# A change to a kernel

A Trainium2 kernel in raw Bass for eight cores. Each change is traced through the code before it is run; then its result is given, and at the end why.

## The inputs

From the reference program:

~~~python
kernel_name = 'mk_sandwich_d1_jaxref_4096_e2ca48'
def setup_inputs(seed: int = 0):
    np.random.seed(seed)
    _w = jnp.asarray
    def _L0_attn_setup():
        import jax, jax.numpy as jnp
        import numpy as np
        H = 4096
        D = H // 4
        key = jax.random.key(seed)
        k1, k2, k3, k4, k5 = jax.random.split(key, 5)
        x = jax.random.normal(k1, (4, 4096, H), dtype=jnp.float32)
        s_in = 1.0 / np.sqrt(H)
        Wqkv = jax.random.normal(k2, (H, 3 * D), dtype=jnp.float32) * s_in
        bqkv = jax.random.normal(k3, (3 * D,), dtype=jnp.float32) * 0.01
        Wo = jax.random.normal(k4, (D, H), dtype=jnp.float32) * (1.0 / np.sqrt(D))
        bo = jax.random.normal(k5, (H,), dtype=jnp.float32) * 0.01
        return {'x': x, 'Wqkv': Wqkv, 'bqkv': bqkv, 'Wo': Wo, 'bo': bo}
    _L0_attn_in = _L0_attn_setup()
    def _L0_ffn_setup():
        import jax, jax.numpy as jnp
        import numpy as np
        HID, INT, LAT, NE, K = (4096, 8192, 2048, 8, 2)
        LN_EPS = 1e-05
        def _layernorm(x, gamma, beta):
            mu = jnp.mean(x, axis=-1, keepdims=True)
            var = jnp.var(x, axis=-1, keepdims=True)
            return (x - mu) * jax.lax.rsqrt(var + LN_EPS) * gamma + beta
        key = jax.random.key(seed)
        ks = jax.random.split(key, 8)
        s = lambda d: 1.0 / np.sqrt(d)
        return {'hidden_states': jax.random.normal(ks[0], (4, 2048, HID), jnp.float32), 'gate_w': jax.random.normal(ks[1], (HID, NE), jnp.float32) * s(HID), 'up_w': jax.random.normal(ks[2], (HID, INT), jnp.float32) * s(HID), 'down_w': jax.random.normal(ks[3], (INT, HID), jnp.float32) * s(INT), 'fc1_w': jax.random.normal(ks[4], (HID, LAT), jnp.float32) * s(HID), 'fc2_w': jax.random.normal(ks[5], (LAT, HID), jnp.float32) * s(LAT), 'expert_w': jax.random.normal(ks[6], (LAT, LAT), jnp.float32), 'ln_gamma': jnp.ones((HID,), jnp.float32), 'ln_beta': jnp.zeros((HID,), jnp.float32)}
    _L0_ffn_in = _L0_ffn_setup()
    _d = {
        "L0_attn_x": _L0_attn_in["x"],
        "L0_attn_Wqkv": _L0_attn_in["Wqkv"],
        "L0_attn_bqkv": _L0_attn_in["bqkv"],
        "L0_attn_Wo": _L0_attn_in["Wo"],
        "L0_attn_bo": _L0_attn_in["bo"],
        "L0_ffn_gate_w": _L0_ffn_in["gate_w"],
        "L0_ffn_up_w": _L0_ffn_in["up_w"],
        "L0_ffn_down_w": _L0_ffn_in["down_w"],
        "L0_ffn_fc1_w": _L0_ffn_in["fc1_w"],
        "L0_ffn_fc2_w": _L0_ffn_in["fc2_w"],
        "L0_ffn_expert_w": _L0_ffn_in["expert_w"],
        "L0_ffn_ln_gamma": _L0_ffn_in["ln_gamma"],
        "L0_ffn_ln_beta": _L0_ffn_in["ln_beta"],
    }
    _x0 = _d["L0_attn_x"]
    _d["L0_attn_x"] = jax.random.normal(jax.random.fold_in(jax.random.key(seed), 1), (4, 2048, 4096), dtype=_x0.dtype)
    del _x0
    return _d
~~~

## The kernel

This version passes the check below. Parts that the changes do not touch are left out, as marked.

~~~python
import contextlib
import numpy as np
import ml_dtypes
import concourse.bass as bass
import concourse.mybir as mybir
F32 = mybir.dt.float32
BF16 = mybir.dt.bfloat16
AF = mybir.ActivationFunctionType
ALU = mybir.AluOpType
AX = mybir.AxisListType
B, S, H = 4, 2048, 4096
TOK = 1024
D = 1024
EPS = 1e-5
INT = 8192
LAT = 2048
NE = 8
KB = 1024
DGE = 4096
BASE = 4224
bf16 = ml_dtypes.bfloat16
XORD = (2, 3, 0, 1)
def o_koth(dc, b):
    if dc < 4:
        return 4 * (b - 2) + dc
    return 2 * dc + (b - 2)
def o_voth(j, b, tc):
    return 16 + 8 * j + 4 * (b - 2) + tc
def o_q(dc, b):
    return 48 + 2 * dc + b
def o_kown(dc, b):
    return 64 + 2 * dc + b
def o_vown(j, b, tc):
    return 80 + 8 * j + 4 * b + tc
def is_v(o):
    return 16 <= o < 48 or o >= 80
def n_kq(o):
    if o < 16:
        return o + 1
    if o < 48:
        return 16
    return 16 + o - 47 if o < 80 else 48
def n_v(o):
    if o < 48:
        return o - 15
    return 32 if o < 80 else 32 + o - 79
def f_fc1(lc, h):
    return lc + 2 * h if lc < 2 else 2 * lc + h
RING = (192, 176, 184, 200, 64)
F_EX, F_UA, F_UB = 32, 64, 128
T_EX, T_UA, T_DA, T_UB, T_DB, T_END = 16, 24, 56, 104, 136, 160
def ring_slot(n):
    if n == 0:
        return 0
    if n < 3:
        return 4 + n
    if n >= T_DB:
        return (n - T_DB) % 4
    return (n - 2) % 5
def prev_tile(n):
    return max(m for m in range(n) if ring_slot(m) == ring_slot(n))
def ring_count(n):
    return 16 * sum(1 for m in range(n + 1) if ring_slot(m) == ring_slot(n))
def build_program():
    nc = bass.Bass("TRN2", target_bir_lowering=False, dynamic_dma_scratch_size=DGE)
    def din(name, shape, dt=F32):
        return nc.dram_tensor(name, shape, dt, kind="ExternalInput")
    xb = din("xb", [4, 128, 32, 512])
    xn = din("xn", [8, 128, H])
    Wq = din("Wq", [8, 128, 32, 128])
    Wk = din("Wk", [8, 128, 32, 128])
    Wv = din("Wv", [8, 128, 16, 256])
    Wo = din("Wo", [8, 128, 8, 512])
    Wf1 = din("Wf1", [16, 128, 32, 128])
    Wex = din("Wex", [8, 128, 2, 16, 128])
    Wup = din("Wup", [64, 128, 32, 128])
    Wf2 = din("Wf2", [8, 2, 128, 8, 512])
    WdA = din("WdA", [8, 4, 128, 8, 512])
    WdB = din("WdB", [8, 2, 128, 8, 512])
    WdB2 = din("WdB2", [8, 128, 6, 512])
    WdC = din("WdC", [10, 128, H])
    Wg = din("Wg", [128, 32, NE])
    cst = din("cst", [128, 17])
    bo_d = din("bo_d", [1, H])
    gam_d = din("gam_d", [1, H])
    bet_d = din("bet_d", [1, H])
    ones_bf = din("ones_bf", [128, 128], BF16)
    ident_bf = din("ident_bf", [128, 128], BF16)
    ident_f = din("ident_f", [128, 128])
    ones_f = din("ones_f", [128, 128])
    out_d = nc.dram_tensor("out", [8, 128, H], F32, kind="ExternalOutput")
    y_d = nc.dram_tensor("y_d", [8, 128, H], F32, kind="Internal")
    pa_d = nc.dram_tensor("pa_d", [8, 128, H], F32, kind="Internal")
    pb_d = nc.dram_tensor("pb_d", [8, 128, H], F32, kind="Internal")
    es = contextlib.ExitStack()
    def at(name, shape, dt, off):
        return nc.alloc_sbuf_tensor_at(name, shape, dt, offset=BASE + int(off))
    Ko = at("Ko", [128, 8, TOK], BF16, 0)
    Vo = at("Vo", [128, 8, D], BF16, 16 * KB)
    Kn = at("Kn", [128, 8, TOK], BF16, 32 * KB)
    Vn = at("Vn", [128, 8, D], BF16, 48 * KB)
    qb = at("qb", [128, 8, TOK], BF16, 64 * KB)
    XOFF = {2: 80, 3: 112, 0: 144, 1: 176}
    xc = {b: at(f"xc{b}", [128, 32, 512], BF16, XOFF[b] * KB) for b in range(4)}
    w1 = [at(f"w1_{s}", [128, 4096], BF16, (32 + 8 * s) * KB) for s in range(5)]
    wa = [at(f"wa_{s}", [128, 4096], BF16, (80 + 8 * s) * KB) for s in range(4)]
    m_rep = at("m_rep", [128, 512], F32, 72 * KB)
    t_rep = at("t_rep", [128, 512], F32, 74 * KB)
    sq = [at(f"sq{s}", [128, 2, 512], BF16, (76 + 2 * s) * KB) for s in range(2)]
    qst = [at(f"qst{s}", [128, 512], F32, (112 + 2 * s) * KB) for s in range(2)]
    PT = [at(f"PT{h}", [128, 16, 512], BF16, (144 + 16 * h) * KB) for h in range(2)]
    Pb = [at(f"Pb{s}", [128, 2048], BF16, (176 + 4 * s) * KB) for s in range(2)]
    ao = [at(f"ao{h}", [128, 8, 512], BF16, (192 + 8 * h) * KB) for h in range(2)]
    wo = [at(f"wo{f}", [128, 8, 512], BF16, ((112 + 8 * f) if f < 4 else (80 + 8 * (f - 4))) * KB)
          for f in range(8)]
    xs = [at(f"xs{s}", [128, H], F32, (144 + 16 * s) * KB) for s in range(2)]
    bo_rep = at("bo_rep", [128, H], F32, 176 * KB)
    ob = [at(f"ob{s}", [128, H], BF16, (64 + 8 * s) * KB) for s in range(2)]
    hid = [at(f"hid{h}", [128, 32, 512], BF16, 32 * h * KB) for h in range(2)]
    wf = [at(f"wf{s}", [128, 4096], BF16, RING[s] * KB) for s in range(5)]
    wf += [at(f"wf{5 + s}", [128, 4096], BF16, (144 + 8 * s) * KB) for s in range(2)]
    lat = at("lat", [128, 16, TOK], BF16, 80 * KB)
    moe = at("moe", [128, 16, TOK], BF16, 144 * KB)
    hb = at("hb", [128, 32, TOK], BF16, 80 * KB)
    sta = [at(f"sta{s}", [128, 512], F32, (72 + 2 * s) * KB) for s in range(4)]
    stb = [at(f"stb{s}", [128, 512], F32, (64 + 2 * s) * KB) for s in range(8)]
    wc = [at(f"wc{k}", [128, H], BF16, (8 * k if k < 6 else 144 + 8 * (k - 6)) * KB) for k in range(10)]
    pt = [at(f"pt{s}", [128, H], F32, o * KB) for s, o in enumerate((80, 96, 64))]
    gam = at("gam", [128, H], F32, 176 * KB)
    bet = at("bet", [128, H], F32, 192 * KB)
    yb = at("yb", [128, H], F32, 48 * KB)
    junk2 = [at(f"junk2_{k}", [128, 2048], BF16, (112 + 8 * k) * KB) for k in range(2)]
    MISC = 208 * KB
    r_rep = [at(f"r_rep{b}", [128, 512], F32, MISC + 2 * KB * b) for b in range(4)]
    s_rep = at("s_rep", [128, TOK], F32, MISC)
    rl = [at(f"rl{s}", [128, 512], BF16, MISC + 4 * KB + KB * s) for s in range(2)]
    junk = [at(f"junk{k}", [128, 1024], BF16, MISC + (4 + 2 * k) * KB) for k in range(2)]
    mo = [MISC + 8 * KB]
    def small(name, shape, dt=F32):
        n = int(np.prod(shape[1:])) * (4 if dt == F32 else 2)
        o = mo[0]
        mo[0] += (n + 31) // 32 * 32
        return at(name, shape, dt, o)
    onb = small("onb", [128, 128], BF16)
    idb = small("idb", [128, 128], BF16)
    idf = small("idf", [128, 128])
    gw = small("gw", [128, 32, NE], BF16)
    cs = small("cs", [128, 17])
    rcol = small("rcol", [128, 16])
    mx4 = small("mx4", [128, 2, 4])
    nmx = small("nmx", [128, 2])
    ncol = small("ncol", [128, 2])
    rsum = small("rsum", [128, 2])
    rrec = small("rrec", [128, 2])
    so = small("so", [128, 8, 8])
    so2 = small("so2", [128, 8, 4])
    ysum = small("ysum", [128, 8, 2])
    vyq = small("vyq", [128, 8, 4])
    c1 = small("c1", [128, 8, 10])
    cy = small("cy", [128, 8])
    epse = small("epse", [128, 8])
    vy = small("vy", [128, 8])
    mx8 = small("mx8", [128, 8, 8])
    scol = small("scol", [128, 8])
    sv1 = at("sv1", [128, 8, 8], F32, 117 * KB)
    sv2 = at("sv2", [128, 8, 4], F32, 117 * KB + 256)
    zs1 = at("zs1", [128, 8, 2], F32, 117 * KB + 384)
    zs2 = at("zs2", [128, 8, 2], F32, 117 * KB + 448)
    onf = small("onf", [128, 128])
    c2 = at("c2", [128, 8, 16], F32, 116 * KB)
    assert BASE + mo[0] <= nc.sbuf_usable_end, mo[0]
    bqc, bvc, epsc = cs[:, 0:8], cs[:, 8:16], cs[:, 16:17]
    psp = es.enter_context(nc.psum_tensor("psp", [128, 8, 512], F32))
    def psb(bank):
        return psp[:, bank].bitcast(BF16).rearrange("p (a b) -> p a b", b=128)
    def sem(name):
        return es.enter_context(nc.semaphore(name))
    s_cst, s_gw = sem("s_cst"), sem("s_gw")
    x_ld = [sem(f"x_ld{b}") for b in range(4)]
    x2_ld = [sem(f"x2_ld{p}") for p in range(4)]
    w1_ld = [sem(f"w1_ld{s}") for s in range(5)]
    wa_ld = [sem(f"wa_ld{s}") for s in range(4)]
    wo_ld = [sem(f"wo_ld{f}") for f in range(8)]
    wf_ld = [sem(f"wf_ld{s}") for s in range(7)]
    wc_ld = sem("wc_ld")
    sq_rdy, sq_use, st_sum, st_var, st_sd = (sem(n) for n in ("sq_rdy", "sq_use", "st_sum", "st_var", "st_sd"))
    xc_rdy, r_rdy, rc_mm, rc_cp = (sem(n) for n in ("xc_rdy", "r_rdy", "rc_mm", "rc_cp"))
    qkv_mm, kq_ev, q_b, v_ev = (sem(n) for n in ("qkv_mm", "kq_ev", "q_b", "v_ev"))
    s_mm, s_max, p_exp, p_nrm, t_mm, pt_ev, pv_mm, pv_ev = (
        sem(n) for n in ("s_mm", "s_max", "p_exp", "p_nrm", "t_mm", "pt_ev", "pv_mm", "pv_ev"))
    bo_ld = sem("bo_ld")
    xs_ld = [sem(f"xs_ld{s}") for s in range(2)]
    y_st = [sem(f"y_st{s}") for s in range(2)]
    o_mm, o_ev, o_sq, o_var, o_sd, yh, h_bias, h_tok, vy_sq, ht_mm, ht_ev = (
        sem(n) for n in ("o_mm", "o_ev", "o_sq", "o_var", "o_sd", "yh", "h_bias", "h_tok", "vy_sq", "ht_mm", "ht_ev"))
    f_mm, lat_ev, moe_ev, rl_ev, h_ev = (sem(n) for n in ("f_mm", "lat_ev", "moe_ev", "rl_ev", "h_ev"))
    g_mm, g_top, sr_mm, sr_cp = (sem(n) for n in ("g_mm", "g_top", "sr_mm", "sr_cp"))
    wt_used, dn_mm, pa_ev, pb_ev, vv_ev = (sem(n) for n in ("wt_used", "dn_mm", "pa_ev", "pb_ev", "vv_ev"))
    pa_st = [sem(f"pa_st{s}") for s in range(4)]
    pa_ld = [sem(f"pa_ld{s}") for s in range(8)]
    pb_st = [sem(f"pb_st{s}") for s in range(8)]
    pt_ld = [sem(f"pt_ld{s}") for s in range(3)]
    g_ld, b_ld, yb_ld = sem("g_ld"), sem("b_ld"), sem("yb_ld")
    v_sq, v_var, v_sd, z_rdy, z_sq, z_var, z_sd, z_c, w_rdy, o_add = (
        sem(n) for n in ("v_sq", "v_var", "v_sd", "z_rdy", "z_sq", "z_var", "z_sd", "z_c", "w_rdy", "o_add"))
    o_st = [sem(f"o_st{s}") for s in range(3)]
    s_onf, sq_add, own_sum, own_mm = (sem(n) for n in ("s_onf", "sq_add", "own_sum", "own_mm"))
    def tokens(tc):
        return slice((tc % 4) * 128, (tc % 4) * 128 + 128)
    def pool(g):
        def load_x(b, p):
            return g.dma_start(xc[b][:, 8 * p:8 * p + 8], xb[b, :, 8 * p:8 * p + 8])
        def load_w1(n):
            if n >= 5:
                m = n - 5
                last = o_koth(m, 3) if m < 8 else o_voth((m - 8) // 2, 3, 3)
                g.wait_ge(qkv_mm, last + 1)
            src = Wk[n].rearrange("p a b -> p (a b)") if n < 8 else Wv[n - 8].rearrange("p a b -> p (a b)")
            g.dma_start(w1[n % 5][:], src).then_inc(w1_ld[n % 5], 16)
        for p in range(4):
            load_x(2, p).then_inc(x2_ld[p], 16)
        g.dma_start(gw[:], Wg[:]).then_inc(s_gw, 16)
        for n in range(4):
            load_w1(n)
        for p in range(4):
            load_x(3, p).then_inc(x_ld[3], 16)
        load_w1(4)
        load_w1(5)
        for p in range(4):
            load_x(0, p).then_inc(x_ld[0], 16)
        for n in range(6, 10):
            load_w1(n)
        for p in range(4):
            load_x(1, p).then_inc(x_ld[1], 16)
        for n in range(10, 16):
            load_w1(n)
        for n in range(8):
            s = (1, 2, 3, 0)[n % 4]
            if n < 4:
                m = (11, 12, 13, 15)[n]
                g.wait_ge(qkv_mm, o_voth((m - 8) // 2, 3, 3) + 1)
            else:
                g.wait_ge(qkv_mm, o_q(n - 4, 1) + 1)
            g.dma_start(w1[s][:], Wq[n].rearrange("p a b -> p (a b)")).then_inc(w1_ld[s], 16)
        for n in range(16):
            if n == 0:
                g.wait_ge(qkv_mm, o_voth(3, 2, 3) + 1)
            if n == 4:
                g.wait_ge(q_b, 16)
                for f in range(4):
                    g.dma_start(wo[f][:], Wo[f]).then_inc(wo_ld[f], 16)
            if n >= 4:
                m = n - 4
                g.wait_ge(qkv_mm, (o_kown(m, 1) if m < 8 else o_vown((m - 8) // 2, 1, 3)) + 1)
            src = Wk[n].rearrange("p a b -> p (a b)") if n < 8 else Wv[n - 8].rearrange("p a b -> p (a b)")
            g.dma_start(wa[n % 4][:], src).then_inc(wa_ld[n % 4], 16)
        for f in range(4, 8):
            g.wait_ge(qkv_mm, o_vown(2 + (f - 4) // 2, 1, 3) + 1)
            g.dma_start(wo[f][:], Wo[f]).then_inc(wo_ld[f], 16)
        def free_slot(n):
            if n == 0:
                g.wait_ge(o_mm, 32)
            elif n < 3:
                g.wait_ge(y_st[0], 64)
                g.wait_ge(vy_sq, 28)
            elif n < 5:
                g.wait_ge(o_ev, 64)
            elif n == 5:
                g.wait_ge(o_mm, 64)
            elif n == 6:
                g.wait_ge(ht_mm, 28)
            else:
                m = prev_tile(n)
                if m < T_EX:
                    g.wait_ge(f_mm, f_fc1(m, 1) + 1)
                elif m < T_UA:
                    g.wait_ge(f_mm, F_EX + 4 * (m - T_EX) + 4)
                elif m < T_DA:
                    g.wait_ge(f_mm, F_UA + 2 * (m - T_UA) + 2)
                elif m < T_UB:
                    fb, t = divmod(m - T_DA, 6)
                    if t < 5:
                        g.wait_ge(wt_used, 5 * fb + t + 1)
                    else:
                        g.wait_ge(dn_mm, 8 * fb + 8)
                elif m < T_DB:
                    g.wait_ge(f_mm, F_UB + 2 * (m - T_UB) + 2)
                else:
                    fb, t = divmod(m - T_DB, 3)
                    if t < 2:
                        g.wait_ge(wt_used, 40 + 2 * fb + t + 1)
                    else:
                        g.wait_ge(dn_mm, 64 + 8 * fb + 8)
        for n in range(T_END):
            free_slot(n)
            s = ring_slot(n)
            dst = wf[s][:]
            if n < T_EX:
                src = Wf1[n].rearrange("p a b -> p (a b)")
            elif n < T_UA:
                src = Wex[n - T_EX].rearrange("p a b c -> p (a b c)")
            elif n < T_DA:
                src = Wup[n - T_UA].rearrange("p a b -> p (a b)")
            elif n < T_UB:
                fb, t = divmod(n - T_DA, 6)
                src = (Wf2[fb, t] if t < 2 else WdA[fb, t - 2]).rearrange("p a b -> p (a b)")
            elif n < T_DB:
                src = Wup[32 + n - T_UB].rearrange("p a b -> p (a b)")
            else:
                fb, t = divmod(n - T_DB, 3)
                src = (WdB[fb, t] if t < 2 else WdB2[fb]).rearrange("p a b -> p (a b)")
                if t == 2:
                    dst = wf[s][:, 0:3072]
            g.dma_start(dst, src).then_inc(wf_ld[s], 16)
            if n < T_DB and n >= T_UB and (n - T_UB) % 6 == 5 and n < T_UB + 24:
                k = 6 + (n - T_UB) // 6
                g.wait_ge(dn_mm, 64)
                g.dma_start(wc[k][:], WdC[k]).then_inc(wc_ld, 16)
            if n >= T_DB and (n - T_DB) % 3 == 2 and 1 <= (n - T_DB) // 3 <= 6:
                k = (n - T_DB) // 3 - 1
                g.wait_ge(f_mm, F_UB + 64)
                g.dma_start(wc[k][:], WdC[k]).then_inc(wc_ld, 16)
    def pe(t):
        def bank_of(o):
            if o >= 4:
                if is_v(o - 4):
                    t.wait_ge(v_ev, n_v(o - 4))
                else:
                    t.wait_ge(kq_ev, n_kq(o - 4))
            return 4 + o % 4
        def kq_group(o, w, x, first_bi=None):
            bank = bank_of(o)
            for c in range(32):
                if first_bi is not None and c % 4 == 0:
                    t.wait_ge(xc_rdy, 8 * first_bi + c // 4 + 1)
                mm = t.matmul(psp[:, bank], w[:, 128 * c:128 * c + 128], x[:, c],
                              start=(c == 0), stop=(c == 31))
            mm.then_inc(qkv_mm, 1)
        def v_group(o, wlo, whi, x, tc):
            bank = bank_of(o)
            for c in range(32):
                w = wlo if c < 16 else whi
                cc = c % 16
                mm = t.matmul(psp[:, bank, 0:256], x[:, c, 128 * tc:128 * tc + 128],
                              w[:, 256 * cc:256 * cc + 256], start=(c == 0), stop=(c == 31))
            mm.then_inc(qkv_mm, 1)
        def stats(bi, b):
            if bi > 0:
                t.wait_ge(st_var, bi)
                t.wait_ge(x_ld[b], 64)
            for p in range(4):
                if bi == 0:
                    t.wait_ge(x2_ld[p], 16)
                for c in range(8 * p, 8 * p + 8):
                    mm = t.matmul(psp[:, 0], onb[:], xc[b][:, c], start=(c == 0), stop=(c == 31))
                if p == 3:
                    mm.then_inc(st_sum, 1)
                for e in range(4 * p, 4 * p + 4):
                    t.wait_ge(sq_rdy, 16 * bi + e + 1)
                    t.matmul(psp[:, 1], onb[:], sq[e % 2][:, 0], start=(e == 0), stop=False)
                    t.matmul(psp[:, 1], onb[:], sq[e % 2][:, 1], start=False,
                             stop=(e == 15)).then_inc(sq_use, 1)
        def own_stats(bi):
            t.wait_ge(st_var, bi)
            t.wait_ge(own_sum, bi - 1)
            t.matmul(psp[:, 0], onf[:], m_rep[:], start=True, stop=True)
            t.matmul(psp[:, 1], onf[:], t_rep[:], start=True, stop=True).then_inc(own_mm, 1)
        def r_columns(blocks, n_rdy):
            t.wait_ge(r_rdy, n_rdy)
            for k, b in enumerate(blocks):
                for q in range(4):
                    mm = t.matmul(psp[:, 2, 4 * k + q:4 * k + q + 1], r_rep[b][0:1, 128 * q:128 * q + 128],
                                  idf[0:1, 0:1], start=True, stop=True)
            mm.then_inc(rc_mm, 1)
        t.wait_ge(s_cst, 64)
        stats(0, 2)
        for dc in range(4):
            t.wait_ge(w1_ld[dc], 16)
            kq_group(o_koth(dc, 2), w1[dc], xc[2], 0 if dc == 0 else None)
        stats(1, 3)
        for dc in range(4):
# ... lines 382 to 388 left out
        for j in range(4):
# ... lines 390 to 392 left out
            for b in (2, 3):
                for tc in range(4):
                    v_group(o_voth(j, b, tc), w1[n0 % 5], w1[n1 % 5], xc[b], tc)
                if j == 0 and b == 3:
                    own_stats(2)
                if j == 3 and b == 2:
                    own_stats(3)
        for dc in range(8):
# ... lines 401 to 418 left out
        def scores(i):
# ... lines 420 to 428 left out
            for n, kg in enumerate((2, 3, 0, 1)):
                if i >= 2 and n == 2:
                    t.wait_ge(pt_ev, 2 * (i - 1))
                keys = (Kn if kg < 2 else Ko)
# ... lines 433 to 437 left out
        def transposes(i):
            base = 4 * (i % 2)
            t.wait_ge(p_nrm, i + 1)
            for g2 in range(2):
                dst = psb(base + g2)
                for j in range(8):
                    kc = 8 * g2 + j
                    mm = t.transpose(dst[:, j], Pb[i % 2][:, 128 * kc:128 * kc + 128], idb[:])
                mm.then_inc(t_mm, 1)
        def pv(h):
            for dc in range(8):
                n = 8 * h + dc
                if n >= 4:
                    t.wait_ge(pv_ev, n - 3)
                for kc in range(16):
                    src = Vn[:, kc] if kc < 8 else Vo[:, kc - 8]
                    mm = t.matmul(psp[:, n % 4], src[:, 128 * dc:128 * dc + 128], PT[h][:, kc],
                                  start=(kc == 0), stop=(kc == 15))
                mm.then_inc(pv_mm, 1)
# ... lines 457 to 480 left out
        def hid_t(i):
            for p in range(4):
                n = 4 * i + p
                t.wait_ge(h_tok, n + 1)
                if n >= 2:
                    t.wait_ge(ht_ev, n - 1)
                dst = psb(6 + n % 2)
                for j in range(8):
                    c = 8 * p + j
                    mm = t.transpose(dst[:, j], ob[i % 2][:, 128 * c:128 * c + 128], idb[:])
                mm.then_inc(ht_mm, 1)
# ... lines 492 to 495 left out
        def fgroup(f, w, nk, x, h):
            for c in range(nk):
                mm = t.matmul(psp[:, f % 4], w[:, 128 * c:128 * c + 128],
                              x[:, c] if nk == 32 else x[:, c, 512 * h:512 * h + 512],
                              start=(c == 0), stop=(c == nk - 1))
            mm.then_inc(f_mm, 1)
        def wait_tile(n):
            t.wait_ge(wf_ld[ring_slot(n)], ring_count(n))
        def fc1(lc, h):
            f = f_fc1(lc, h)
            if f < 4:
                t.wait_ge(o_ev, 64)
            else:
                t.wait_ge(lat_ev, f - 3)
            wait_tile(lc)
            fgroup(f, wf[ring_slot(lc)], 32, hid[h], h)
# ... lines 512 to 535 left out
        for mc in range(16):
            n = T_EX + mc // 2
            wait_tile(n)
            for h in range(2):
                f = F_EX + 2 * mc + h
                if mc == 0 and h == 0:
                    t.wait_ge(lat_ev, 32)
                if f >= F_EX + 4:
                    t.wait_ge(moe_ev, f - F_EX - 3)
                fgroup(f, wf[ring_slot(n)][:, 2048 * (mc % 2):2048 * (mc % 2) + 2048], 16, lat, h)
        def up(half):
            f0 = F_UA if half == 0 else F_UB
            for ic in range(32):
                n = (T_UA if half == 0 else T_UB) + ic
# ... lines 550 to 561 left out
        def down_tile(n, kcs, tile_k0, is_start, is_stop, free):
            wait_tile(n)
            w = wf[ring_slot(n)]
            for tc in range(8):
                if is_start:
                    free(tc)
                for k, (src, c) in enumerate(kcs):
                    mm = t.matmul(psp[:, tc], src[:, c, 128 * tc:128 * tc + 128],
                                  w[:, 512 * k:512 * k + 512],
                                  start=(is_start and k == 0), stop=(is_stop and k == len(kcs) - 1))
                if is_stop:
                    mm.then_inc(dn_mm, 1)
# ... lines 574 to 577 left out
        for fb in range(8):
            def free_a(tc):
                if fb == 0:
                    if tc < 4:
                        t.wait_ge(rl_ev, 61 + tc)
                    elif tc == 4:
                        t.wait_ge(g_top, 1)
                    else:
                        t.wait_ge(sr_cp, 1)
                else:
                    t.wait_ge(pa_ev, 8 * (fb - 1) + tc + 1)
# ... lines 589 to 593 left out
        for fb in range(8):
            def free_b(tc):
                if fb == 0:
                    if tc < 4:
                        t.wait_ge(rl_ev, 125 + tc)
                    else:
                        t.wait_ge(pa_ev, 57 + tc)
                else:
                    t.wait_ge(pb_ev, 8 * (fb - 1) + tc + 1)
            for q in range(3):
                kcs = [(hb, 8 * q + k) for k in range(8 if q < 2 else 6)]
                down_tile(T_DB + 3 * fb + q, kcs, 0, q == 0, q == 2, free_b)
        t.wait_ge(wc_ld, 160)
        for tc in range(8):
            for fb in range(8):
                if tc == 0:
                    t.wait_ge(pb_ev, 57 + fb)
                else:
                    t.wait_ge(vv_ev, 8 * (tc - 1) + fb + 1)
# ... lines 613 to 616 left out
    def dve(v):
# ... lines 618 to 633 left out
        def kq_evict(o, dst, b):
            v.wait_ge(qkv_mm, o + 1)
            v.tensor_mul(dst, psp[:, 4 + o % 4], r_rep[b][:]).then_inc(kq_ev, 1)
        def own_sums(b, u):
            v.wait_ge(x_ld[b], 64)
            v.wait_ge(r_rdy, 2 + b)
            f = slice(256 * u, 256 * u + 256)
            v.reduce_sum(m_rep[:, f], xc[b][:, :, f].rearrange("p c t -> p t c"), axis=AX.X)
# ... lines 642 to 708 left out
        def row_max(i):
            base = 4 * (i % 2)
            for n, kg in enumerate((2, 3, 0, 1)):
                v.wait_ge(s_mm, 4 * i + n + 1)
                v.reduce_max(mx4[:, i % 2, kg:kg + 1], psp[:, base + kg], axis=AX.X)
            v.drain()
            v.reduce_max(nmx[:, i % 2:i % 2 + 1], mx4[:, i % 2], axis=AX.X, negate=True)
            v.drain()
            if i >= 2:
                v.wait_ge(p_exp, i - 1)
            v.tensor_scalar_mul(ncol[:, i % 2:i % 2 + 1], nmx[:, i % 2:i % 2 + 1], 1.0 / 32.0).then_inc(s_max, 1)
        def normalise(i):
            s = i % 2
            v.wait_ge(p_exp, i + 1)
            v.reciprocal(rrec[:, s:s + 1], rsum[:, s:s + 1])
            v.drain()
            v.tensor_scalar_mul(Pb[s][:], Pb[s][:], rrec[:, s:s + 1]).then_inc(p_nrm, 1)
        def pt_evict(i):
            base = 4 * (i % 2)
            for g2 in range(2):
                v.wait_ge(t_mm, 2 * i + g2 + 1)
                v.tensor_copy(PT[i // 4][:, 8 * g2:8 * g2 + 8, tokens(i)], psb(base + g2)).then_inc(pt_ev, 1)
# ... lines 731 to 737 left out
        def o_evict(i):
            if i >= 2:
                v.wait_ge(ht_mm, 4 * (i - 1))
            for f in range(8):
                g = 8 * i + f
                v.wait_ge(o_mm, g + 1)
                v.scalar_tensor_tensor(ob[i % 2][:, 512 * f:512 * f + 512], psp[:, g % 6], 1.0,
                                       bo_rep[:, 512 * f:512 * f + 512], ALU.mult, ALU.add,
                                       accum_out=so[:, i, f:f + 1]).then_inc(o_ev, 1)
        def ht_evict(i):
            for p in range(4):
                n = 4 * i + p
                v.wait_ge(ht_mm, n + 1)
                v.tensor_copy(hid[i // 4][:, 8 * p:8 * p + 8, tokens(i)], psb(6 + n % 2)).then_inc(ht_ev, 1)
        def col(i, k):
            return c1[:, i, k:k + 1]
        def y_row(i):
# ... lines 755 to 759 left out
            v.tensor_scalar_mul(col(i, 2), col(i, 0), 1.0 / H)
            v.drain()
            v.tensor_mul(col(i, 3), col(i, 2), col(i, 2))
            v.drain()
            v.scalar_tensor_tensor(col(i, 4), col(i, 1), 1.0 / H, col(i, 3),
                                   ALU.mult, ALU.subtract).then_inc(o_var, 1)
            v.wait_ge(o_sd, i + 1)
            v.reciprocal(col(i, 6), col(i, 5))
            v.drain()
            v.wait_ge(xs_ld[i % 2], 16 * (i // 2 + 1))
            for u in range(2):
                f = slice(2048 * u, 2048 * u + 2048)
                v.scalar_tensor_tensor(xs[i % 2][:, f], ob[i % 2][:, f], col(i, 6), xs[i % 2][:, f],
                                       ALU.mult, ALU.add, accum_out=ysum[:, i, u:u + 1]).then_inc(yh, 1)
            v.scalar_tensor_tensor(cy[:, i:i + 1], col(i, 2), -1.0, col(i, 6), ALU.mult, ALU.mult)
            v.wait_ge(yh, 2 * i + 2)
            v.reduce_sum(col(i, 7), ysum[:, i], axis=AX.X)
            v.drain()
            v.tensor_scalar_mul(col(i, 8), col(i, 7), -1.0 / H).then_inc(h_bias, 1)
        v.wait_ge(bo_ld, 16)
        for i in range(8):
            o_evict(i)
            if i > 0:
                ht_evict(i - 1)
            y_row(i)
        ht_evict(7)
        v.wait_ge(vy_sq, 32)
        v.reduce_sum(vy[:], vyq[:], axis=AX.X)
        v.drain()
        v.tensor_scalar(vy[:], vy[:], 1.0 / H, EPS, ALU.mult, ALU.add)
        v.drain()
        v.scalar_tensor_tensor(epse[:], vy[:], EPS, vy[:], ALU.mult, ALU.mult)
        v.wait_ge(g_mm, 1)
        for tc in range(8):
            v.max(mx8[:, tc], psp[:, 4, 8 * tc:8 * tc + 8])
        v.drain()
        v.tensor_add(scol[:].unsqueeze(2), mx8[:, :, 0:1], mx8[:, :, 1:2]).then_inc(g_top, 1)
        v.wait_ge(sr_mm, 1)
        v.tensor_copy(s_rep[:].rearrange("p (a b) -> p a b", b=512), psp[:, 5:7]).then_inc(sr_cp, 1)
        v.wait_ge(sr_cp, 1)
        v.wait_ge(y_st[0], 64)
        v.wait_ge(y_st[1], 64)
        for mc in range(16):
            for h in range(2):
                f = F_EX + 2 * mc + h
                v.wait_ge(f_mm, f + 1)
                v.tensor_mul(moe[:, mc, 512 * h:512 * h + 512], psp[:, f % 4],
                             s_rep[:, 512 * h:512 * h + 512]).then_inc(moe_ev, 1)
        def h_square(half):
            for e in range(64):
                n = 64 * half + e
                v.wait_ge(rl_ev, n + 1)
                v.tensor_mul(hb[:, e // 2, 512 * (e % 2):512 * (e % 2) + 512],
                             rl[n % 2][:], rl[n % 2][:]).then_inc(h_ev, 1)
        h_square(0)
        h_square(1)
        for fb in range(8):
            for tc in range(8):
                v.wait_ge(pa_ld[tc], 16 * (fb + 1))
                v.wait_ge(dn_mm, 64 + 8 * fb + tc + 1)
                v.tensor_add(stb[tc][:], psp[:, tc], stb[tc][:]).then_inc(pb_ev, 1)
        def e(i, k):
            return c2[:, i, k:k + 1]
        def v_evict(i, fbs):
            v.wait_ge(pt_ld[i % 3], 16 * (i // 3 + 1))
            for fb in fbs:
                f = slice(512 * fb, 512 * fb + 512)
                v.wait_ge(dn_mm, 128 + 8 * i + fb + 1)
                v.scalar_tensor_tensor(pt[i % 3][:, f], psp[:, fb], 1.0, pt[i % 3][:, f], ALU.mult, ALU.add,
                                       accum_out=sv1[:, i, fb:fb + 1]).then_inc(vv_ev, 1)
        def z_row(i):
            v.wait_ge(vv_ev, 8 * i + 8)
            v.reduce_sum(e(i, 0), sv1[:, i], axis=AX.X)
            v.wait_ge(v_sq, 4 * i + 4)
            v.reduce_sum(e(i, 1), sv2[:, i], axis=AX.X)
            v.drain()
            v.tensor_scalar_mul(e(i, 2), e(i, 0), 1.0 / H)
            v.drain()
            v.tensor_mul(e(i, 3), e(i, 2), e(i, 2))
            v.drain()
            v.scalar_tensor_tensor(e(i, 4), e(i, 1), 1.0 / H, e(i, 3),
                                   ALU.mult, ALU.subtract).then_inc(v_var, 1)
            if i == 0:
                v.wait_ge(g_ld, 16)
                v.wait_ge(b_ld, 16)
            for u in range(2):
                f = slice(2048 * u, 2048 * u + 2048)
                v.scalar_tensor_tensor(pt[i % 3][:, f], pt[i % 3][:, f], e(i, 2), gam[:, f],
                                       ALU.subtract, ALU.mult)
            v.wait_ge(v_sd, i + 1)
            v.reciprocal(e(i, 6), e(i, 5))
            v.drain()
            for u in range(2):
                f = slice(2048 * u, 2048 * u + 2048)
                v.scalar_tensor_tensor(pt[i % 3][:, f], pt[i % 3][:, f], e(i, 6), bet[:, f],
                                       ALU.mult, ALU.add, accum_out=zs1[:, i, u:u + 1]).then_inc(z_rdy, 1)
        def z_stats(i):
            v.wait_ge(z_rdy, 2 * i + 2)
            v.reduce_sum(e(i, 7), zs1[:, i], axis=AX.X)
            v.wait_ge(z_sq, 2 * i + 2)
            v.reduce_sum(e(i, 8), zs2[:, i], axis=AX.X)
            v.drain()
            v.tensor_scalar_mul(e(i, 9), e(i, 7), 1.0 / H)
            v.drain()
            v.tensor_mul(e(i, 10), e(i, 9), e(i, 9))
            v.drain()
            v.scalar_tensor_tensor(e(i, 11), e(i, 8), 1.0 / H, e(i, 10),
                                   ALU.mult, ALU.subtract).then_inc(z_var, 1)
            v.wait_ge(z_sd, i + 1)
            v.reciprocal(e(i, 13), e(i, 12))
            v.drain()
            v.scalar_tensor_tensor(e(i, 14), e(i, 9), -1.0, e(i, 13), ALU.mult, ALU.mult)
            v.drain()
            v.tensor_add(e(i, 15), e(i, 14), cy[:, i:i + 1]).then_inc(z_c, 1)
        def add_y(i):
            v.wait_ge(yb_ld, 16 * (i + 1))
            for u in range(2):
                f = slice(2048 * u, 2048 * u + 2048)
                v.wait_ge(w_rdy, 2 * i + u + 1)
                v.tensor_add(pt[i % 3][:, f], pt[i % 3][:, f], yb[:, f]).then_inc(o_add, 1)
        for i in range(9):
            if i > 0:
# ... lines 882 to 892 left out
    def act(s):
        def stats(bi, b):
            for k in range(16):
                n = 16 * bi + k
                if bi == 0:
                    s.wait_ge(x2_ld[k // 4], 16)
                elif k == 0:
                    s.wait_ge(x_ld[b], 64)
                if n >= 2:
                    s.wait_ge(sq_use, n - 1)
                s.activation(sq[k % 2][:], xc[b][:, 2 * k:2 * k + 2], AF.Square).then_inc(sq_rdy, 1)
            s.wait_ge(st_var, bi + 1)
            s.activation(t_rep[:], t_rep[:], AF.Sqrt, bias=epsc).then_inc(st_sd, 1)
        def v_evict(o, dst, k):
            s.wait_ge(qkv_mm, o + 1)
            s.activation(dst, psp[:, 4 + o % 4, 0:256], AF.Identity, scale=rcol[:, k:k + 1]).then_inc(v_ev, 1)
# ... lines 909 to 912 left out
        def own_square(b, k):
            if k == 0:
                s.wait_ge(x_ld[b], 64)
                if b == 0:
                    s.wait_ge(sq_use, 32)
                else:
                    s.wait_ge(own_sum, 1)
            elif k >= 2:
                s.wait_ge(sq_add, 15 * b + k - 1)
            s.activation(sq[k % 2][:], xc[b][:, 2 * k:2 * k + 2], AF.Square).then_inc(sq_rdy, 1)
        def own_sd(b):
            s.wait_ge(st_var, 3 + b)
            s.activation(t_rep[:], t_rep[:], AF.Sqrt, bias=epsc).then_inc(st_sd, 1)
# ... lines 926 to 928 left out
        for j in range(4):
            for b in (2, 3):
                for tc in range(4):
                    v_evict(o_voth(j, b, tc), Vo[:, 4 * (b - 2) + tc, 256 * j:256 * j + 256], 4 * (b - 2) + tc)
                    if j == 1 and b == 2 and tc == 0:
                        own_sd(0)
                    if j == 2:
# ... lines 936 to 950 left out
        def softmax_exp(i):
            base, k = 4 * (i % 2), i % 2
            s.wait_ge(s_max, i + 1)
            if i >= 2:
                s.wait_ge(t_mm, 2 * (i - 1))
            s.activation(Pb[k][:].rearrange("p (a b) -> p a b", b=512), psp[:, base:base + 4], AF.Exp,
                         bias=ncol[:, k:k + 1], scale=1.0 / 32.0,
                         accum_out=rsum[:, k:k + 1]).then_inc(p_exp, 1)
        def pv_evict(h):
            for dc in range(8):
                n = 8 * h + dc
                s.wait_ge(pv_mm, n + 1)
                s.activation(ao[h][:, dc], psp[:, n % 4], AF.Identity, bias=bvc[:, dc:dc + 1]).then_inc(pv_ev, 1)
# ... lines 964 to 968 left out
        for i in range(8):
            for p in range(4):
                s.wait_ge(o_ev, 8 * i + 2 * p + 2)
                if p >= 2:
                    s.wait_ge(o_sq, 4 * i + p - 1)
                elif i > 0:
                    s.wait_ge(vy_sq, 4 * i + p - 1)
                s.activation(junk[p % 2][:], ob[i % 2][:, 1024 * p:1024 * p + 1024], AF.Square,
# ... lines 977 to 990 left out
        def lat_evict(f, lc, h):
            s.wait_ge(f_mm, f + 1)
            s.activation(lat[:, lc, 512 * h:512 * h + 512], psp[:, f % 4], AF.Copy).then_inc(lat_ev, 1)
        for h in range(2):
# ... lines 995 to 999 left out
        def relu(half):
            f0 = F_UA if half == 0 else F_UB
            for e in range(64):
                n = 64 * half + e
                s.wait_ge(f_mm, f0 + e + 1)
                if n >= 2:
                    s.wait_ge(h_ev, n - 1)
                s.activation(rl[n % 2][:], psp[:, (f0 + e) % 4], AF.Relu).then_inc(rl_ev, 1)
        relu(0)
        for fb in range(8):
            for tc in range(8):
                n = 8 * fb + tc
                s.wait_ge(dn_mm, n + 1)
                if n >= 4:
                    s.wait_ge(pa_st[n % 4], 16 * (n // 4))
                s.activation(sta[n % 4][:], psp[:, tc], AF.Copy).then_inc(pa_ev, 1)
        relu(1)
        for i in range(9):
            if i > 0:
                s.wait_ge(v_var, i)
                s.activation(c2[:, i - 1, 5:6], c2[:, i - 1, 4:5], AF.Sqrt, bias=epse[:, i - 1:i]).then_inc(v_sd, 1)
                for u in range(2):
                    f = slice(2048 * u, 2048 * u + 2048)
                    s.wait_ge(z_rdy, 2 * (i - 1) + u + 1)
                    s.activation(junk2[u][:], pt[(i - 1) % 3][:, f], AF.Square,
                                 accum_out=zs2[:, i - 1, u:u + 1]).then_inc(z_sq, 1)
                s.wait_ge(z_var, i)
                s.activation(c2[:, i - 1, 12:13], c2[:, i - 1, 11:12], AF.Sqrt, bias=epsc).then_inc(z_sd, 1)
                s.wait_ge(z_c, i)
                for u in range(2):
                    f = slice(2048 * u, 2048 * u + 2048)
                    s.activation(pt[(i - 1) % 3][:, f], pt[(i - 1) % 3][:, f], AF.Identity,
                                 scale=c2[:, i - 1, 13:14], bias=c2[:, i - 1, 15:16]).then_inc(w_rdy, 1)
            if i < 8:
                for p in range(4):
                    f = slice(1024 * p, 1024 * p + 1024)
                    s.wait_ge(vv_ev, 8 * i + 2 * p + 2)
                    s.activation(junk2[p // 2][:, 1024 * (p % 2):1024 * (p % 2) + 1024], pt[i % 3][:, f], AF.Square,
                                 accum_out=sv2[:, i, p:p + 1]).then_inc(v_sq, 1)
    def sp(y):
        y.dma_start(onb[:], ones_bf[:]).then_inc(s_cst, 16)
        y.dma_start(idb[:], ident_bf[:]).then_inc(s_cst, 16)
        y.dma_start(idf[:], ident_f[:]).then_inc(s_cst, 16)
        y.dma_start(cs[:], cst[:]).then_inc(s_cst, 16)
        y.dma_start(onf[:], ones_f[:]).then_inc(s_onf, 16)
        y.wait_ge(t_mm, 16)
        y.dma_start(bo_rep[:], bo_d[0:1, :].broadcast_to([128, H])).then_inc(bo_ld, 16)
        for i in range(2):
            y.wait_ge(pv_mm, 8 * i + 8)
            y.dma_start(xs[i][:], xn[i]).then_inc(xs_ld[i], 16)
        for i in range(8):
            y.wait_ge(yh, 2 * i + 2)
            y.dma_start(y_d[i], xs[i % 2][:]).then_inc(y_st[i % 2], 16)
            if i < 6:
                y.wait_ge(y_st[i % 2], 16 * (i // 2 + 1))
                y.wait_ge(vy_sq, 4 * i + 4)
                y.dma_start(xs[i % 2][:], xn[i + 2]).then_inc(xs_ld[i % 2], 16)
        for fb in range(8):
            for tc in range(8):
                n = 8 * fb + tc
                y.wait_ge(pa_ev, n + 1)
                y.dma_start(pa_d[tc, :, 512 * fb:512 * fb + 512], sta[n % 4][:]).then_inc(pa_st[n % 4], 16)
        def load_pa(fb, tc):
            if fb > 0:
                y.wait_ge(pb_st[tc], 16 * fb)
            y.dma_start(stb[tc][:], pa_d[tc, :, 512 * fb:512 * fb + 512]).then_inc(pa_ld[tc], 16)
        for s in range(4):
            y.wait_ge(pa_st[s], 256)
        y.wait_ge(f_mm, F_UB + 64)
        for tc in range(8):
            load_pa(0, tc)
        for fb in range(8):
            for tc in range(8):
                y.wait_ge(pb_ev, 8 * fb + tc + 1)
                y.dma_start(pb_d[tc, :, 512 * fb:512 * fb + 512], stb[tc][:]).then_inc(pb_st[tc], 16)
                if fb < 7 and tc >= 2:
                    load_pa(fb + 1, tc - 2)
            if fb < 7:
                load_pa(fb + 1, 6)
                load_pa(fb + 1, 7)
        def load_pt(i):
            y.wait_ge(pb_st[i], 128)
            y.dma_start(pt[i % 3][:], pb_d[i]).then_inc(pt_ld[i % 3], 16)
        def load_y(i):
            y.dma_start(yb[:], y_d[i]).then_inc(yb_ld, 16)
        y.wait_ge(dn_mm, 128)
        load_pt(0)
        y.dma_start(gam[:], gam_d[0:1, :].broadcast_to([128, H])).then_inc(g_ld, 16)
        y.dma_start(bet[:], bet_d[0:1, :].broadcast_to([128, H])).then_inc(b_ld, 16)
        load_pt(1)
        for s in range(2):
            y.wait_ge(y_st[s], 64)
        for tc in range(8):
            y.wait_ge(pb_st[tc], 128)
        load_y(0)
        load_pt(2)
        for i in range(8):
            for u in range(2):
                f = slice(2048 * u, 2048 * u + 2048)
                y.wait_ge(o_add, 2 * i + u + 1)
                y.dma_start(out_d[i, :, f], pt[i % 3][:, f]).then_inc(o_st[i % 3], 16)
            if i < 7:
                load_y(i + 1)
            if i < 5:
                y.wait_ge(o_st[i % 3], 32 * (i // 3 + 1))
                load_pt(i + 3)
        for s in range(3):
            y.wait_ge(o_st[s], 32 * (3 if s < 2 else 2))
    with nc.Block() as blk:
        blk.gpsimd(pool)
        blk.tensor(pe)
        blk.vector(dve)
        blk.scalar(act)
        blk.sync(sp)
    es.close()
    return nc
_TW_CACHE = {}
def _tile(W, nk, n):
    W = np.asarray(W)
    K, N = W.shape
    return np.ascontiguousarray(
        W.reshape(K // (128 * nk), nk, 128, N // n, n).transpose(3, 0, 2, 1, 4))
def _tiled_weights(inp):
    key = id(inp["L0_attn_Wqkv"])
    if key in _TW_CACHE:
        return _TW_CACHE[key]
    wqkv = np.asarray(inp["L0_attn_Wqkv"])
    dn = np.asarray(inp["L0_ffn_down_w"])
    ex = _tile(inp["L0_ffn_expert_w"], 16, 128)[:, 0]
    tw = {
        "Wq": _tile(wqkv[:, 0:D], 32, 128)[:, 0],
        "Wk": _tile(wqkv[:, D:2 * D], 32, 128)[:, 0],
        "Wv": _tile(wqkv[:, 2 * D:3 * D], 16, 256).reshape(8, 128, 16, 256),
        "Wo": _tile(inp["L0_attn_Wo"], 8, 512)[:, 0],
        "Wf1": _tile(inp["L0_ffn_fc1_w"], 32, 128)[:, 0],
        "Wex": np.ascontiguousarray(ex.reshape(8, 2, 128, 16, 128).transpose(0, 2, 1, 3, 4)),
        "Wup": _tile(inp["L0_ffn_up_w"], 32, 128)[:, 0],
        "Wf2": _tile(inp["L0_ffn_fc2_w"], 8, 512),
        "WdA": _tile(dn[0:4096], 8, 512),
        "WdB": _tile(dn[4096:6144], 8, 512),
        "WdB2": _tile(dn[6144:6912], 6, 512)[:, 0],
# ... lines 1141 to 1170 left out
_PROG_CACHE = {}
# ... lines 1172 to 1194 left out
~~~

## The check

Each version is built for the chip and then run in the instruction-level simulator with its race detector on. The run must end, and the outputs must be finite and agree with the reference within bounds. A version can fail by a data race, a semaphore race, a deadlock, NaN or inf, wrong values, a read of memory that it has not written, or a refusal by the build. The simulator fills memory that was never written with NaN and refuses most reads of bytes that still belong to an earlier tile. The race detector takes semaphore waits and drains, with what follows from them, as order. Queue order serves between TensorE's matmuls and transposes, except in the row-tile case below; on another engine it does not order a compute instruction's write after an earlier compute instruction's read, whatever the distance. It also counts as data races, when nothing orders them, two engines on one PSUM bank and 32-partition quadrant, reads included; two matmuls from different row tiles of one tiling mode into one bank and quadrant; and two Pool instructions in which different Q7 cores both read or both write the same 16 partitions, the cores being counted from each operand's start partition. A wait on an engine's compute instruction covers its earlier compute instructions. Most reads of SBUF or PSUM bytes last written under another tensor's name are refused, padding included.

## Change 1, to the kernel above

~~~diff
--- before.py
+++ after.py
@@ -91,7 +91,6 @@
     out_d = nc.dram_tensor("out", [8, 128, H], F32, kind="ExternalOutput")
     y_d = nc.dram_tensor("y_d", [8, 128, H], F32, kind="Internal")
     pa_d = nc.dram_tensor("pa_d", [8, 128, H], F32, kind="Internal")
-    pb_d = nc.dram_tensor("pb_d", [8, 128, H], F32, kind="Internal")
     es = contextlib.ExitStack()
     def at(name, shape, dt, off):
         return nc.alloc_sbuf_tensor_at(name, shape, dt, offset=BASE + int(off))
@@ -197,7 +196,6 @@
     g_mm, g_top, sr_mm, sr_cp = (sem(n) for n in ("g_mm", "g_top", "sr_mm", "sr_cp"))
     wt_used, dn_mm, pa_ev, pb_ev, vv_ev = (sem(n) for n in ("wt_used", "dn_mm", "pa_ev", "pb_ev", "vv_ev"))
     pa_st = [sem(f"pa_st{s}") for s in range(4)]
-    pa_ld = [sem(f"pa_ld{s}") for s in range(8)]
     pb_st = [sem(f"pb_st{s}") for s in range(8)]
     pt_ld = [sem(f"pt_ld{s}") for s in range(3)]
     g_ld, b_ld, yb_ld = sem("g_ld"), sem("b_ld"), sem("yb_ld")
@@ -291,6 +289,13 @@
                         g.wait_ge(wt_used, 40 + 2 * fb + t + 1)
                     else:
                         g.wait_ge(dn_mm, 64 + 8 * fb + 8)
+        def add_partials(fb):
+            for tc in range(8):
+                if fb == 0 and tc < 4:
+                    g.wait_ge(pa_st[tc], 256)
+                g.wait_ge(pb_ev, 8 * fb + tc + 1)
+                g.dma_start(pa_d[tc, :, 512 * fb:512 * fb + 512], stb[tc][:],
+                            accum_op=ALU.add).then_inc(pb_st[tc], 16)
         for n in range(T_END):
             free_slot(n)
             s = ring_slot(n)
@@ -320,6 +325,9 @@
                 k = (n - T_DB) // 3 - 1
                 g.wait_ge(f_mm, F_UB + 64)
                 g.dma_start(wc[k][:], WdC[k]).then_inc(wc_ld, 16)
+            if n >= T_DB + 5 and (n - T_DB) % 3 == 2:
+                add_partials((n - T_DB) // 3 - 1)
+        add_partials(7)
     def pe(t):
         def bank_of(o):
             if o >= 4:
@@ -815,9 +823,12 @@
         h_square(1)
         for fb in range(8):
             for tc in range(8):
-                v.wait_ge(pa_ld[tc], 16 * (fb + 1))
+                if fb > 0:
+                    v.wait_ge(pb_st[tc], 16 * fb)
+                elif tc >= 4:
+                    v.wait_ge(pa_st[tc - 4], 256)
                 v.wait_ge(dn_mm, 64 + 8 * fb + tc + 1)
-                v.tensor_add(stb[tc][:], psp[:, tc], stb[tc][:]).then_inc(pb_ev, 1)
+                v.tensor_copy(stb[tc][:], psp[:, tc]).then_inc(pb_ev, 1)
         def e(i, k):
             return c2[:, i, k:k + 1]
         def v_evict(i, fbs):
@@ -1059,27 +1070,9 @@
                 n = 8 * fb + tc
                 y.wait_ge(pa_ev, n + 1)
                 y.dma_start(pa_d[tc, :, 512 * fb:512 * fb + 512], sta[n % 4][:]).then_inc(pa_st[n % 4], 16)
-        def load_pa(fb, tc):
-            if fb > 0:
-                y.wait_ge(pb_st[tc], 16 * fb)
-            y.dma_start(stb[tc][:], pa_d[tc, :, 512 * fb:512 * fb + 512]).then_inc(pa_ld[tc], 16)
-        for s in range(4):
-            y.wait_ge(pa_st[s], 256)
-        y.wait_ge(f_mm, F_UB + 64)
-        for tc in range(8):
-            load_pa(0, tc)
-        for fb in range(8):
-            for tc in range(8):
-                y.wait_ge(pb_ev, 8 * fb + tc + 1)
-                y.dma_start(pb_d[tc, :, 512 * fb:512 * fb + 512], stb[tc][:]).then_inc(pb_st[tc], 16)
-                if fb < 7 and tc >= 2:
-                    load_pa(fb + 1, tc - 2)
-            if fb < 7:
-                load_pa(fb + 1, 6)
-                load_pa(fb + 1, 7)
         def load_pt(i):
             y.wait_ge(pb_st[i], 128)
-            y.dma_start(pt[i % 3][:], pb_d[i]).then_inc(pt_ld[i % 3], 16)
+            y.dma_start(pt[i % 3][:], pa_d[i]).then_inc(pt_ld[i % 3], 16)
         def load_y(i):
             y.dma_start(yb[:], y_d[i]).then_inc(yb_ld, 16)
         y.wait_ge(dn_mm, 128)
~~~

### Trace

1. The hunks, in order.
 - `pb_d` is removed from DRAM.
 - The eight `pa_ld` semaphores are removed.
 - `add_partials(fb)` is added on Pool. It waits on `pa_st` and `pb_ev`, then issues a DMA with `accum_op=ALU.add` from `stb[tc]` into `pa_d[tc, :, 512*fb...]`, incrementing `pb_st[tc]`.
 - Calls are placed in the tile loop for n >= T_DB+5 with (n-T_DB)%3 == 2, and once after it with 7.
 - DVE waits on `pb_st` or `pa_st` in place of `pa_ld`, and copies PSUM to `stb` instead of adding.
 - SP loses `load_pa`, the `pb_d` stores and the waits on `pa_st` and `f_mm`. `load_pt` now reads `pa_d[i]`.

2. Which calls run? T_DB = 136 and T_END = 160. n = 141 gives (5//3)-1 = 0, n = 144 gives 1, and n = 159 gives (23//3)-1 = 6. The final call gives 7. All eight `fb` occur once, so each `pb_st[tc]` gets 8 × 16 = 128. That is the value SP waits for in `load_pt` and in its loop over `tc`.

3. Legality. The Trainium skill's DMA page ties accumulation during DMA to GpSimd (SWDGE). This DMA is on Pool, both sides are F32, and each side is [128, 512]. The DRAM rows are 2 KiB runs with a pitch of 16 KiB, and no element is named twice. `v.tensor_copy(stb[tc][:], psp[:, tc])` is a PSUM read by DVE into SBUF with equal shapes. The parameter name `accum_op` is taken as the builder's; no printed line contradicts it.

4. Is `pa_d` complete before an accumulate reads it? SP stores `pa_d[tc]` with `pa_st[n % 4]` and n = 8*fb+tc, so n%4 = tc%4. Each `pa_st` receives 64/4 = 16 stores, or 256. At fb = 0, tc = 0 Pool waits `pa_st[0]` >= 256, which covers every column of `pa_d[0]` and `pa_d[4]`. At tc = 4 that wait has already been passed on the same queue. tc = 3 and 7 rest on `pa_st[3]`. Since 256 is the full total, mixed completions cannot fake it. The bytes are therefore written and landed before the read-modify-write.

5. Can two accumulates meet? The DMA page warns that an accumulating DMA loses a write landing between its read and its write. The slices (tc, fb) are disjoint across the 64 DMAs, and each meets one earlier plain store, closed in step 4. The later reader is `load_pt(i)` after `pb_st[i]` >= 128, so all eight accumulates into `pa_d[i]` have landed. No unordered pair is left here.

6. First DVE write of `stb`. `stb[0..3]` occupy 64 to 72 KiB and `stb[4..7]` occupy 72 to 80 KiB.
 - The first half lies over `wf[4]`. The last tile in slot 4 has (n-2)%5 = 4 and n < 136, so n = 131, a `Wup` tile of the second half. SP's `f_mm` wait protected it before. Now `v.wait_ge(dn_mm, 64 + 8 * fb + tc + 1)` at fb = 0, tc = 0 asks for 65, an increment by a down matmul issued after the whole second up phase. The TensorE page states that matmuls start and complete in program order, so the reads of tile 131 are over, and its load was waited for through `wait_tile`. `dn_mm` orders the write.
 - The second half lies over `sta[0..3]`: `stb[4]` at 72 KiB is `sta[0]`. DVE waits `pa_st[0]` >= 256 at tc = 4, and `pa_st[3]` at tc = 7. All stores from those slots have read their source, and ACT's writes precede the stores through `pa_ev`. The overlay is clean.

7. Reuse of `stb`. At fb = 1, tc = 0 DVE waits `pb_st[0]` >= 16, the accumulate of fb 0. At fb = 7 it waits 112. The DMA for fb+1 on that semaphore follows `pb_ev` of the copy, which follows the wait, so one DMA per `pb_st[tc]` is in flight and intermediate counts are exact. In the other direction, Pool waits `pb_ev` >= 8*fb+tc+1 before reading `stb[tc]`. Both directions are semaphore-ordered, and the absence of a load into `stb` leaves no unwritten read because the copy writes the whole tile.

8. Could Pool's in-order queue now block itself? For `add_partials(0)`, the tiles of fb 0 and fb 1 (136 to 141) have been issued. Tile 140 (slot 0) waits for tile 136: `wt_used` 41. Tile 141 (slot 1) waits for tile 137: `wt_used` 42. Both are reached by PE in fb 0 without any accumulate. Pool then waits `pb_ev` up to 8, which needs `dn_mm` 72 from tiles 136 to 138, already loaded. DVE at fb 0 needs only `pa_st`, supplied by SP independently.

9. A middle trip, `add_partials(3)` at n = 150. It needs `pb_ev` 32, so `dn_mm` 96 from tiles 145 to 147, issued earlier. DVE at fb 3 needs `pb_st` 48, from `add_partials(2)` at n = 147, also earlier. PE's `free_b` at fb 3 needs `pb_ev` 17 to 24, from DVE at fb 2, which needs `add_partials(1)` at n = 144. Tile 150 itself waits for tile 146 (fb 3, t = 1), that is `wt_used` 48, which PE reaches after those same `pb_ev` counts. Every dependency points backwards on Pool.

10. The last trip. n = 159 waits for tile 155 (fb 6, t = 1), needing DVE at fb 5, hence `add_partials(4)` from n = 153. `add_partials(6)` follows, and `add_partials(7)` needs DVE at fb 7, which waits `pb_st` 112 from call 6. The `wc` loads stand before the calls at their n; four before T_DB and six after give `wc_ld` 160, and the last is issued at n = 156. The lines placing `wt_used` are left out, but they are unchanged. No cycle forms.

11. What did the removed SP waits also cover? `pt[0]` at 80 KiB overlays `hb`, and `y.wait_ge(dn_mm, 128)` still precedes it. `pt[2]` at 64 KiB overlays all `stb` and `sta`. It follows `pb_st` >= 128 for all eight, hence all reads of `stb`; Pool passed the `pa_st` waits before those DMAs, so the `sta` reads follow transitively. `gam`, `bet` and `yb` follow `dn_mm` 128, after the PE reads of the ring slots and `hid`. These orders survive the deletions.

12. PSUM and values. PE's next start on bank tc still waits `pb_ev`, and the final phase waits `pb_ev` 57+fb. The fp32 sum of both partials is formed in the DMA instead of DVE; `v_evict` then adds the third part. No scale or index changes. Remaining printed uses of `pb_d` and `pa_ld` are all removed by the diff.

13. Weighing. No fault was found. The riskiest new access is the accumulate into `pa_d`, closed by `g.wait_ge(pa_st[tc], 256)` before it and `y.wait_ge(pb_st[i], 128)` after it. The remaining doubt is the builder's treatment of an accumulating DMA to DRAM. The forecast is a pass.

Verdict before the run: it passes the check (chance of passing: 88 in 100).

### Result

The version passed the check. It also gave the right result on a Trainium2 chip.

## Why change 1 passed

A near version failed with a data race:

~~~text
RaceCondition: Single-core race (core 0)
WRITE(stb4_106) without proper synchronization with prior op READ(sta0_98) that updates pa_st0 to 256, but this WRITE only waited on pa_st0 >= 240. The prior op is SDMA packets on HWDGE queue of SP (qSPDynamicHW) engines 0,1,2,3,4,5,6,7,8,9,10,11,12,13,14,15 (#82 on engine 0).
Prior Instruction I-21263 :  SP DMACopy out=[dt.float32@pa_d_set+2100736:[[4096, 128], [1, 512]]] in=[dt.float32@sta0_98_set:[[512, 128], [1, 512]]] queue=qSPDynamicHW mode=Copy oob_is_err=True cce_op=AluOpType.bypass single_packet=False ant_dge_precooked=True  update:S[pa_st0]+=16
[cut]
~~~

From that version to this one:

~~~diff
--- before.py
+++ after.py
@@ -826,4 +826,6 @@
                 if fb > 0:
                     v.wait_ge(pb_st[tc], 16 * fb)
+                elif tc >= 4:
+                    v.wait_ge(pa_st[tc - 4], 256)
                 v.wait_ge(dn_mm, 64 + 8 * fb + tc + 1)
                 v.tensor_copy(stb[tc][:], psp[:, tc]).then_inc(pb_ev, 1)
~~~

The easiest place to break is the first write of `stb[4]` to `stb[7]`. The code puts `stb[4]` at 72 KiB, the offset of `sta[0]`, and `stb[5]` to `stb[7]` on `sta[1]` to `sta[3]`. SP's stores into `pa_d` still read those `sta` bytes. In the kernel before the change, SP waited `pa_st[s]` >= 256 before `load_pa`, and DVE waited `pa_ld`; both are removed.

The line that takes over is `v.wait_ge(pa_st[tc - 4], 256)` under `elif tc >= 4`. Each `pa_st` slot gets 16 stores of 16, so 256 means every store has finished reading its slot.

The near version lacked exactly that branch. Its message names a write of `stb4` against a read of `sta0` by the store that brings `pa_st0` to 256, with only 240 known. The address 2100736 is tc 4, fb 7, so n = 60, and ACT's last wait on that slot is 16 * 15 = 240, the likely source of DVE's knowledge. Pool's own 256 wait comes before its accumulate and does not hold the DVE copy.

The rule, from the message, is that a write over bytes a DMA still reads must be ordered after that DMA's read, here by a wait on its full count. The accumulates are ordered by `pa_st` before them and `pb_st` after them.

The trace in hindsight. Step 6 decided it: it placed `stb[4]` over `sta[0]` and closed the overlay with the `pa_st` waits at 256 on DVE, the pair that the near version's message names. Step 4 separately closed the accumulate after the plain stores, and step 5 the reader after the accumulates.

The ordering in step 6 of tile 131's reads before `dn_mm` 65 leans on the left-out place where the second `up` call stands. The counts in steps 8 to 10 lean partly on the left-out lines that increment `wt_used`, as step 10 says.

The result settles the doubt of step 13: the builder accepts an accumulating DMA into DRAM, and the chip run gave the right result.

To carry over. When a staged load is dropped so that an engine writes a buffer directly, check that the new writer itself waits for the full DMA count of every store still reading the bytes the buffer overlays; a wait on another queue covers it only if a semaphore orders the write after that wait.
